# A change to a kernel

A Trainium2 kernel in raw Bass. Each change is traced through the code before it is run; then its result is given, and at the end why.

## The inputs

From the reference program:

~~~python
kernel_name = 'mk_xattn_ffn_d2_seqx_r8_a9e6c0'
~~~

The reference program's inputs, by name, type and shape:

~~~text
x: float32 [32, 128, 128]
ctx_1024: float32 [32, 120, 128]
mask_BxS2_bk0: bool [32, 120]
mask_1x1xSxS2_ik0: int32 [1, 1, 128, 120]
L0_xattn_ln_x_w: float32 [128]
L0_xattn_ln_x_b: float32 [128]
L0_xattn_ln_l_w: float32 [128]
L0_xattn_ln_l_b: float32 [128]
L0_xattn_Wq: float32 [128, 512]
L0_xattn_Wkv: float32 [128, 1024]
L0_xattn_q_scale: float32 [64]
L0_xattn_k_scale: float32 [64]
L0_xattn_Wo: float32 [512, 128]
L0_xattn_ln_o_w: float32 [128]
L0_xattn_ln_o_b: float32 [128]
L0_ffn_Wm: float32 [1536, 128]
L0_ffn_Wp: float32 [128, 1536]
L0_ffn_Wc1: float32 [32, 128]
L0_ffn_Wc2: float32 [1536, 32]
L1_xattn_w_q: float32 [128, 128]
L1_xattn_w_k: float32 [128, 128]
L1_xattn_w_v: float32 [128, 128]
L1_xattn_w_o: float32 [128, 128]
L1_ffn_g1: float32 [128]
L1_ffn_Wq: float32 [128, 128]
L1_ffn_Wdkv: float32 [128, 64]
L1_ffn_Wuk: float32 [64, 128]
L1_ffn_Wuv: float32 [64, 128]
L1_ffn_Wo: float32 [128, 128]
L1_ffn_g2: float32 [128]
L1_ffn_gate_w: float32 [128, 8]
L1_ffn_w1: float32 [8, 128, 256]
L1_ffn_w2: float32 [8, 256, 128]
~~~

## The kernel

This version passes the check below. Parts that the changes do not touch are left out, as marked.

~~~python
from contextlib import ExitStack, contextmanager
import concourse.bass as bass
from concourse import mybir
ALU = mybir.AluOpType
ACT = mybir.ActivationFunctionType
AX = mybir.AxisListType
F32 = mybir.dt.float32
BF16 = mybir.dt.bfloat16
I32 = mybir.dt.int32
U32 = mybir.dt.uint32
U8 = mybir.dt.uint8
P = 128
# ... lines 13 to 25 left out
def wait(eng, sem, value):
    if isinstance(value, int) and value <= 0:
        return
    eng.wait_ge(sem, value)
# ... lines 30 to 32 left out
    def sem(name):
        given.append(nc.alloc_semaphore(f"{phase}_{name}"))
        return given[-1]
# ... lines 36 to 38 left out
def mega_kernel(nc, x_in, ctx_in, ctxT_in, keep_in, qk_mask_in, cols_in, lnow_in, lnob_in, wq0_in, wkv0_in, wo0_in,
# ... lines 40 to 42 left out
    with ctx:
        def sb(name, shape, dt=F32, stack=ctx):
            return stack.enter_context(nc.sbuf_tensor(name, shape, dt))
# ... lines 46 to 75 left out
        router = dict(same_entry=sb("same_entry", [P, P]), earlier=sb("earlier", [P, P]), history=sb("history", [P, Q4]),
                      maskT=sb("maskT", [P, 3, P]), done=sb("done", [P, 1], I32), wc1=ffn_weights["wc1"], wc2=ffn_weights["wc2"],
                      pooledT=pooledT)
        search = search_tiles(sb)
# ... lines 80 to 84 left out
        l0_ffn(nc, "ffn", psum, X, X2, X3, *moments_of, ident, ones, ffn_weights, router, shared, True)
        attention16(nc, "l1", True, psum, X2, X2, *moments_of, ident, ident_bf, cols, l1_weights, mla_weights, shared, ctxT_in, None,
                    router, search)
# ... lines 88 to 91 left out
        moe(nc, "moe", psum, X2, X3, stats6, mean, rms, mhalf, small, ident, ones, cols, moe_weights, out, router, search)
        flag = nc.values_load(router["done"][0:1, 0:1], min_val=0, max_val=1)
        with nc.If(flag == 0):
            nc.all_engine_barrier()
            l0_ffn(nc, "ffn_again", psum, X, X2, X3, *moments_of, ident, ones, ffn_weights, router, shared, False)
# ... lines 97 to 112 left out
def there(n):
    return not isinstance(n, int) or 0 <= n < B
def l0_attention(nc, psum, X, stats6, mean, rstd, mhalf, small, ident, ident_bf, ones, cols,
# ... lines 116 to 120 left out
    with ExitStack() as sems, ExitStack() as st:
        def sb(name, shape, dt=F32):
            return st.enter_context(nc.sbuf_tensor(name, shape, dt))
        sem = sems.enter_context(signals(nc, "l0"))
# ... lines 125 to 158 left out
        with nc.Block() as block:
            @block.sync
            def _(sp):
# ... lines 162 to 170 left out
                sp.dma_start(lnow[:, :], lnow_in.broadcast_to([P, D])).then_inc(weights_loaded, 16)
                sp.dma_start(lnob[:, :], lnob_in.broadcast_to([P, D])).then_inc(weights_loaded, 16)
# ... lines 173 to 200 left out
            def _(dve):
# ... lines 202 to 219 left out
                for r in (0, 64):
                    dve.tensor_scalar(keep_row[r:r + 1, :, 0:C], keep8[r:r + 1, :].rearrange("a (b c) -> a b c", b=B), 1.0, -NEG_MAX,
                                      ALU.subtract, ALU.mult)
# ... lines 223 to 242 left out
        names = ("ln_made ln_turned kvT_made squared qT_scaled q_proj q_copied kc_proj kc_copied kl_proj kl_copied vc_proj vc_copied "
                 "vl_proj vl_copied ss_summed ss_ready norm_inverted normed qT_turned qT_copied kcT_turned kcT_copied "
                 "klT_turned klT_copied y_stats y_aggr y_var_ready y_inverted y_normed y_weighted y_biased x_added "
                 "x_stats all_scales keep_copied projected projection_taken").split()
# ... lines 247 to 251 left out
        sum_repeated, r_turned, r_copied, pv_done, out_scaled = (
            by_unit(n) for n in ("sum_repeated", "r_turned", "r_copied", "pv_done", "out_scaled"))
# ... lines 254 to 270 left out
        with nc.Block() as block:
            @block.tensor
            def _(pe):
# ... lines 274 to 292 left out
                def turn_kc(m):
                    if there(m):
                        wait(pe, s["normed"], m + 1)
                        wait(pe, s["kc_copied"], min(m + 2, B) if isinstance(m, int) else m + 2)
# ... lines 297 to 299 left out
                def turn_q(m):
                    if there(m):
                        wait(pe, s["normed"], m + 1)
                        wait(pe, s["kl_copied"], min(m + 2, B) if isinstance(m, int) else m + 2)
# ... lines 304 to 323 left out
                def scores(n, u, par):
                    if there(n):
# ... lines 326 to 331 left out
                        for r in range(2):
                            pe.matmul(psum[:, 2 * u + r, 0:2 * K], first_row[64 * r:64 * r + 64, :],
                                      keep_now[par][64 * r:64 * r + 64, :].unsqueeze(1).broadcast_to([64, 2, K]),
# ... lines 335 to 348 left out
                def turn_probs1(n, u):
                    if there(n):
# ... lines 351 to 353 left out
                        else:
                            wait(pe, out_scaled[0], n + 1)
# ... lines 356 to 381 left out
                def project(n):
                    if there(n):
                        wait(pe, out_scaled[1], n + 1)
                        for c in range(4):
                            mm = pe.matmul(psum[:, 5, 0:D], outT[:, c, :], wo[:, c, :], start=(c == 0), stop=(c == 3))
                        mm.then_inc(s["projected"], 1)
# ... lines 388 to 410 left out
            def _(act):
# ... lines 412 to 421 left out
                def make_kvT(m):
                    if there(m):
# ... lines 424 to 426 left out
                        act.activation(kvT[:, 0:C], psum[:, 6, 0:C], ACT.Identity, bias=LNX_B, scale=LNX_W)
                        act.activation(kvT[:, C:K], psum[:, 6, P:2 * P], ACT.Identity, bias=LNL_B,
# ... lines 429 to 451 left out
                def exponentials(n, u):
                    if there(n):
# ... lines 454 to 457 left out
                        for h in range(4):
                            e = act.activation(probs[u][:, h, :], psum[:, 2 * u + h // 2, (h % 2) * K:(h % 2 + 1) * K], ACT.Exp,
                                               bias=n_max[u][:, h:h + 1], accum_out=sums[u][:, h:h + 1])
# ... lines 461 to 466 left out
                def copy_sums(n, u):
                    if there(n):
                        wait(act, r_turned[u], n + 1)
                        wait(act, out_scaled[1 - u], n if u == 0 else n + 1)
                        act.copy(r_spread[:, :, :], psum[:, 4, 0:2 * P].rearrange("p (b q) -> p b q", b=2)).then_inc(r_copied[u], 1)
                def take_projection(n):
                    if there(n):
                        wait(act, s["projected"], n + 1)
# ... lines 475 to 495 left out
            def _(dve):
                def norm_inputs(m):
                    if there(m):
                        if isinstance(m, int) and m >= FIRST:
                            wait(dve, s["all_scales"], 2 * ((m - FIRST) // CHUNK + 1))
                        wait(dve, s["ln_turned"], m)
                        dve.tensor_scalar(ln_x[:, :], row(X, m), mean[:, entries(m)], rstd[:, entries(m)], ALU.subtract, ALU.mult)
                        dve.tensor_scalar(ln_c[0:C, :], row(CT[0:C], m), mean_c[0:C, entries(m)], rstd_c[0:C, entries(m)],
                                          ALU.subtract, ALU.mult).then_inc(s["ln_made"], 1)
# ... lines 505 to 530 left out
                def invert_sums(n, u):
                    if there(n):
# ... lines 533 to 537 left out
                        dve.tensor_copy(r_wide[u][:, :, :].rearrange("p (j r) w -> p j r w", r=2),
                                        r_sums[u][:, :].rearrange("p (r j) -> p j r", r=2).unsqueeze(3).broadcast_to([P, 2, 2, HD])
# ... lines 540 to 545 left out
                def scale_out(n, u):
                    if there(n):
                        wait(dve, pv_done[u], n + 1)
                        wait(dve, r_copied[u], n + 1)
                        if u == 0:
                            wait(dve, s["projected"], n)
                        dve.tensor_tensor(outT[:, 2 * u:2 * u + 2, :], psum[:, 5, 0:256].rearrange("p (b q) -> p b q", b=2),
                                          r_spread[:, :, :], ALU.mult).then_inc(out_scaled[u], 1)
# ... lines 554 to 562 left out
                def y_normalize(n):
                    if there(n):
                        wait(dve, s["y_inverted"], n + 1)
                        wait(dve, s["y_weighted"], n)
                        dve.tensor_scalar(y_norm[:, :], y[:, :], y_moment[:, 0:1], y_rstd[:, :], ALU.subtract,
# ... lines 568 to 590 left out
            def _(pool):
# ... lines 592 to 596 left out
                def norm_qk(m):
                    if there(m):
# ... lines 599 to 601 left out
                        pool.tensor_tensor(qkn[:, :, :].rearrange("p a (h d) -> p (a h) d", d=HD),
                                           qk[:, :, :].rearrange("p a (h d) -> p (a h) d", d=HD),
                                           r_norm[:, :].unsqueeze(2).broadcast_to([P, 3 * H, HD]), ALU.mult).then_inc(s["normed"], 1)
# ... lines 605 to 624 left out
                def later_scales(n):
                    if isinstance(n, int) and -2 < n <= 2:
# ... lines 627 to 643 left out
def l0_ffn(nc, phase, psum, X, X2, XN, stats6, mean, rstd, mhalf, small, ident, ones, weights, router, shared, first_only):
    with ExitStack() as sems, ExitStack() as st:
        def sb(name, shape, dt=F32):
            return st.enter_context(nc.sbuf_tensor(f"{phase}_{name}", shape, dt))
        wm, wp, wc1, wc2 = (weights[k] for k in ("wm", "wp", "wc1", "wc2"))
        same_entry, earlier, history, maskT, done, pooledT = (
            router[k] for k in ("same_entry", "earlier", "history", "maskT", "done", "pooledT"))
# ... lines 651 to 678 left out
        ffn_step(nc, phase, psum, bufs, X, X, X2, XN, stats6, mean, (rstd, small, mhalf), wm, wp, None, pooledT, ident, None, 1,
                 constants, router, shared)
# ... lines 681 to 686 left out
def make_constants(pool, router, shared, zeroed, selected):
    same_entry, earlier = router["same_entry"], router["earlier"]
    own_rows, pairs, own_slots, ONE, bias = (shared[k] for k in ("own_rows", "row_pairs", "own_slots", "ONE", "mla_bias"))
# ... lines 690 to 692 left out
    pool.memset(bias[:, 0, :], 0.0).then_inc(zeroed, 1)
# ... lines 694 to 700 left out
    pool.affine_select(out=bias[:, 0, :], in_=bias[:, 0, :], compare_op=ALU.is_ge, fill=-1e9, base=0,
# ... lines 702 to 729 left out
    for bias in (shared["l1_bias"], shared["mla_bias"]):
        for b in range(1, 4):
            for c in range(4):
                r = (c + b) % 4
                pool.wait_ge(selected, n)
                pool.tensor_copy(bias[32 * r:32 * r + 32, b, :], bias[32 * c:32 * c + 32, 0, :]).then_inc(selected, 1)
                n += 1
def moments(dve, stats6, mean, small, step):
    m_even, v_even, m_odd, v_odd = (stats6[:, :, i] for i in (1, 2, 4, 5))
    dve.tensor_tensor(small[:, 0, :], m_even, m_odd, ALU.add)
    dve.tensor_tensor(small[:, 1, :], m_even, m_odd, ALU.subtract)
# ... lines 741 to 747 left out
def entries(n, count=1):
    return slice(n, n + count) if isinstance(n, int) else bass.ds(n, count)
# ... lines 750 to 757 left out
def ffn_step(nc, phase, psum, bufs, SRC, X, X2, XN, stats6, mean, scales, wm, wp, maskT, pooledT, ident, done, step,
             constants=None, router=None, shared=None):
# ... lines 760 to 762 left out
    with ExitStack() as sems, ExitStack() as st:
        sem = sems.enter_context(signals(nc, f"{phase}_step{step}"))
# ... lines 765 to 851 left out
        if scales:
            @block.gpsimd
            def _(pool):
                inverse_roots(pool, rstd, scales[1][:, 0, :], scales[2], slice(GB, B)).then_inc(all_scales, 1)
                if constants:
                    constants(pool, router, shared, zeroed, selected)
        @block.vector
        def _(dve):
            def load_in(g):
                wait(dve, in_turned, g)
                for b in range(GB):
# ... lines 863 to 866 left out
                    else:
                        i = dve.tensor_scalar(zn[:, b, :], src, mean[:, entries(n)], rstd[:, entries(n)], ALU.subtract, ALU.mult)
                i.then_inc(in_ready, 1)
            def activate(g, f):
# ... lines 871 to 875 left out
                else:
                    active = maskT[:, f % 3, entries(g * GB + (f // 3) * B, GB)].unsqueeze(2).broadcast_to([P, GB, P])
# ... lines 878 to 920 left out
def route(nc, phase, psum, pooledT, wc1, wc2, same_entry, earlier, history, maskT, done, ident, ones, flag, step):
    with ExitStack() as sems, ExitStack() as st:
        def sb(name, shape, dt=F32):
            return st.enter_context(nc.sbuf_tensor(f"{phase}_{name}_{step}", shape, dt))
        sem = sems.enter_context(signals(nc, f"{phase}_route{step}"))
# ... lines 926 to 962 left out
        def _(pe):
            with where_not_done(pe, flag):
# ... lines 965 to 971 left out
                def total_trials(round_):
                    pe.wait_ge(counted, round_ + 2)
                    pe.matmul(psum[:, 2, 0:3], same_entry[:, :], count[:, :], start=True, stop=True).then_inc(totalled, 1)
                with pe.Fori(0, DIGITS // UNROLL) as i:
                    for k in range(UNROLL):
                        total_trials(i * UNROLL + k)
                total_trials(DIGITS)
# ... lines 979 to 991 left out
        def _(dve):
# ... lines 993 to 997 left out
            with where_not_done(dve, flag):
# ... lines 999 to 1012 left out
                def count_trials(base, trials, round_):
                    dve.tensor_tensor(trial[:, 0:trials], found[:, :].broadcast_to([P, trials]), bits[:, 0:trials],
# ... lines 1015 to 1035 left out
                then(dve.memset(bits[:, 0:1], 1))
                count_trials(at[0], 1, DIGITS)
                at[0] += 3
                then(dve.memset(digit[:, :], 0.0))
                then(dve.tensor_tensor(threshold[:, :], found[:, :].bitcast(F32), sign[:, :], ALU.mult))
                then(dve.tensor_scalar(equal[:, :], logits[:, :], threshold[:, :], None, ALU.is_equal, ALU.add, accum_out=count[:, 1:2]))
                dve.tensor_scalar(hit[:, :], logits[:, :], threshold[:, :], None, ALU.is_gt, ALU.add,
                                  accum_out=count[:, 0:1]).then_inc(counted, 1)
                dve.wait_ge(totalled, DIGITS + 3)
                dve.tensor_scalar(need[:, :], total, -1.0, float(F_ITER), ALU.mult, ALU.add)
                then(dve.tensor_copy(offset[:, :], psum[:, 3, 0:1]))
                then(dve.memset(u[:, :], 1.0))
                then(dve.tensor_tensor_scan(rank[:, :], u[:, :], equal[:, :], offset[:, :], ALU.mult, ALU.add))
                then(dve.scalar_tensor_tensor(equal[:, :], rank[:, :], need[:, :], equal[:, :], ALU.is_le, ALU.mult))
                then(dve.tensor_tensor(chosen[:, :], hit[:, :], equal[:, :], ALU.add))
                then(dve.tensor_tensor(combined[:, :], history[:, :], chosen[:, :], ALU.max))
                then(dve.tensor_tensor(hit[:, :], combined[:, :], history[:, :], ALU.subtract))
                then(dve.tensor_copy(history[:, :], combined[:, :]))
                dve.tensor_scalar(combined[:, :], hit[:, :], 1.0, None, ALU.mult, ALU.add, accum_out=count[:, 0:1]).then_inc(mask_ready, 1)
                dve.wait_ge(mask_turned, 1)
                dve.tensor_copy(maskT[:, :, :], psum[:, 5, 0:3 * P].rearrange("p (j c) -> p j c", j=3))
                then(dve.tensor_scalar(novelty[:, :], psum[:, 6, 0:1], 1.0 / (B * F_ITER), None, ALU.mult))
                then(dve.tensor_scalar(little[:, :], novelty[:, :], 0.7, None, ALU.is_lt))
                then(dve.tensor_copy(done[:, :], little[:, :]))
ROUNDS = 8
UNIT = 4.0 ** (1 - ROUNDS)
def search_tiles(sb):
# ... lines 1063 to 1069 stand in the diff
                final_count=sb("final_count", [P, 2]), offset=sb("offset", [P, 1]), need=sb("need", [P, 1]),
                novelty=sb("novelty", [P, 1]), little=sb("little", [P, 1], I32))
def first_trials(dve, t):
    for d in range(3):
        dve.memset(t["bias"][:, d:d + 1], 0.5 * UNIT - (d + 1))
    dve.memset(t["per_unit"][:, :], UNIT)
    return dve.memset(t["below4"][:, :], 2.0 * UNIT)
def run_round_steps(eng, body):
    for n in range(-2, 4):
        body(n, n % 2, n // 2)
    with eng.Fori(0, ROUNDS - 2) as i:
        body(2 * i + 4, 0, i + 2)
        body(2 * i + 5, 1, i + 2)
    for n in range(2 * ROUNDS, 2 * ROUNDS + 2):
        body(n, n % 2, n // 2)
    with eng.Fori(0, B // 2 - 3 - ROUNDS) as i:
        body(2 * i + 2 * ROUNDS + 2, 0, i + ROUNDS + 1)
        body(2 * i + 2 * ROUNDS + 3, 1, i + ROUNDS + 1)
    for n in range(B - 4, B + 2):
        body(n, n % 2, n // 2)
def attention16(nc, kind, l1, psum, XI, XO, stats6, mean, rstd, mhalf, small, ident, ident_bf, cols,
                weights, joined_from, shared, ctxT_in, moe_weights, router, search):
    H, HD = 16, 8
    K = C if l1 else P
    G1 = cols[:, 6:7]
    steps = run_round_steps if router else lambda eng, body: run_steps(eng, lambda n, par: body(n, par, None))
    with ExitStack() as sems, ExitStack() as st:
        def sb(name, shape, dt=F32):
            return st.enter_context(nc.sbuf_tensor(f"{kind}_{name}", shape, dt))
        sem = sems.enter_context(signals(nc, kind))
        wq, wk, wv, wo = (weights[k] for k in ("wq", "wk", "wv", "wo"))
        V, ONE, own_slots, joined = (shared[k] for k in ("V", "ONE", "own_slots", "joined"))
        bias = shared["l1_bias" if l1 else "mla_bias"]
# ... lines 1103 to 1108 left out
        with nc.Block() as block:
            if joined_from:
                @block.tensor
                def _(pe):
                    pe.matmul(psum[0:32, 0, 0:B], router["wc1"][:, :], router["pooledT"][:, :], start=True, stop=True).then_inc(z_done, 1)
                    pe.transpose(psum[0:LAT, 6, 0:D], joined_from["wdkv"][:, :], ident[:, :]).then_inc(w_turned, 1)
                    pe.wait_ge(z_taken, 1)
                    for q in range(4):
                        mm = pe.matmul(psum[32 * q:32 * q + 32, 1, 0:Q4], search["zr"][:, :], router["wc2"][:, q * Q4:(q + 1) * Q4],
                                       start=True, stop=True)
                    mm.then_inc(logits_done, 1)
                    pe.wait_ge(w_copied, 1)
                    pe.matmul(psum[:, 7, 0:D], shared["wdkvT"][:, :], joined_from["wk"][:, :], start=True, stop=True)
                    pe.matmul(psum[:, 7, D:2 * D], shared["wdkvT"][:, :], joined_from["wv"][:, :], start=True, stop=True).then_inc(w_joined, 1)
                    pe.wait_ge(counted_first, 1)
                    pe.matmul(psum[:, 2, 0:1], router["same_entry"][:, :], search["count"][:, 0:1], start=True, stop=True).then_inc(totalled_first, 1)
                @block.scalar
                def _(act):
                    act.wait_ge(z_done, 1)
                    act.activation(search["zr"][:, :], psum[0:32, 0, 0:B], ACT.Relu).then_inc(z_taken, 1)
                    act.wait_ge(w_turned, 1)
                    act.copy(shared["wdkvT"][:, :], psum[0:LAT, 6, 0:D]).then_inc(w_copied, 1)
                    act.wait_ge(w_joined, 1)
                    act.copy(joined[:, :, :], psum[:, 7, 0:2 * D].rearrange("p (w d) -> p w d", w=2))
            @block.vector
            def _(dve):
                moments(dve, stats6, mean, small, step)
                dve.tensor_scalar(small[:, 0, :], small[:, 3, :], LN_EPS, None, ALU.add).then_inc(var_ready, 1)
                if not l1:
                    dve.tensor_scalar(small[:, 1, :], small[:, 3, :], 1.0 + RMS_EPS, RMS_EPS * LN_EPS, ALU.mult,
                                      ALU.add).then_inc(var_ready, 1)
                if router:
                    t = search
# ... lines 1142 to 1147 stand in the diff
                    dve.tensor_scalar(t["hit"][:, :], t["logits"][:, :], 0.0, None, ALU.is_ge, ALU.add,
                                      accum_out=t["count"][:, 0:1]).then_inc(counted_first, 1)
                    dve.wait_ge(totalled_first, 1)
                    dve.tensor_scalar(t["positive"][:, :], psum[:, 2, 0:1], float(F_ITER), None, ALU.is_ge).then_inc(search_step, 1)
                    dve.wait_ge(search_step, 2)
                    dve.tensor_scalar(t["sign"][:, :], t["positive"][:, :], 2.0, -1.0, ALU.mult, ALU.add).then_inc(search_step, 1)
                    dve.tensor_scalar(t["wanted"][:, :], t["positive"][:, :], float(4 * F_ITER - 2 * F_FULL - 2),
                                      float(F_FULL - 2 * F_ITER + 2), ALU.mult, ALU.add)
                    dve.wait_ge(search_step, 3)
                    dve.tensor_scalar(t["u"][:, :], t["logits"][:, :], t["sign"][:, :], 0.0, ALU.mult, ALU.max).then_inc(search_step, 1)
                    dve.wait_ge(search_step, 4)
                    dve.tensor_scalar(t["bits"][:, :], t["u"][:, :].bitcast(I32), 15, 0xFFFF, ALU.logical_shift_right,
                                      ALU.bitwise_and).then_inc(search_step, 1)
                    dve.wait_ge(search_step, 5)
                    dve.tensor_copy(t["key"][:, :], t["bits"][:, :]).then_inc(search_step, 1)
                    dve.wait_ge(search_step, 6)
                    dve.tensor_scalar(t["bits"][:, :], t["u"][:, :].bitcast(I32), 0x7FFF, None, ALU.bitwise_and).then_inc(search_step, 1)
                    dve.wait_ge(search_step, 7)
                    dve.tensor_scalar(t["low"][:, :], t["bits"][:, :], 1.0, None, ALU.add)
            @block.gpsimd
            def _(pool):
                pool.wait_ge(var_ready, 1 if l1 else 2)
                inverse_roots(pool, rstd, small[:, 0, :], mhalf, slice(0, FIRST))
                if not l1:
                    inverse_roots(pool, scale, small[:, 1, :], mhalf, slice(0, FIRST))
        centred = sb("centred", [P, D])
        zn = sb("zn16", [P, D])
# ... lines 1175 to 1186 left out
        z_turned = sem("z_turned")
        z_copied = sem("z_copied")
        x_out_made = sem("x_out_made")
        scales_made = sem("scales_made")
        qkv_proj = sem("qkv_proj")
        q_copied = sem("q_copied")
        k_copied = sem("k_copied")
        v_copied = sem("v_copied")
        q_spread = sem("q_spread")
        scored = sem("scored")
        max_a_taken = sem("max_a_taken")
        max_b_taken = sem("max_b_taken")
        b_shifted = sem("b_shifted")
        a_exp_done = sem("a_exp_done")
        b_exp_done = sem("b_exp_done")
        turned = [sem(f"turned{g}") for g in range(4)]
        copied = [sem(f"copied{g}") for g in range(4)]
        multiplied = [sem(f"multiplied{g}") for g in range(4)]
        sums_inverted = sem("sums_inverted")
        out_scaled = sem("out_scaled")
        projected = sem("projected")
        projection_added = sem("projection_added")
        x_stats = sem("x_stats")
        c_loaded = [sem(f"c_loaded{i}") for i in range(2)]
        moe_weights_loaded = sem("moe_weights_loaded")
        tried = sem("tried")
        totalled = sem("totalled")
# ... lines 1214 to 1219 stand in the diff
            return router and (not isinstance(k, int) or 0 <= k < 2 * ROUNDS)
        def copy_input(eng, m):
            if there(m):
                wait(eng, z_turned, m + 1)
                wait(eng, qkv_proj, m)
                if l1:
                    eng.tensor_copy(zT[:, :], psum[:, 7, 0:P]).then_inc(z_copied, 1)
                else:
                    eng.tensor_scalar(zT[:, :], psum[:, 7, 0:P], G1, None, ALU.mult).then_inc(z_copied, 1)
        def copy_group(copy, eng, n, g):
            if there(n):
                wait(eng, turned[g], n + 1)
                wait(eng, multiplied[g], n)
                copy(probsT[0:K, g, :, :], psum[0:K, 4 + g % 2, :].rearrange("k (j q) -> k j q", j=4)).then_inc(copied[g], 1)
        def copy_values(copy, eng, m, par):
            if there(m):
                wait(eng, k_copied, m + 1)
                wait(eng, multiplied[3], m - 1)
                placed = V[par][0:K, :].rearrange("k (s c) -> k s c", s=4)[:, :, 0:P].rearrange("k s (t w) -> k s t w", w=32)
                copy(placed[:, :, :, 0:HD],
                     psum[0:K, 7, 3 * P:4 * P].rearrange("k (s t d) -> k s t d", s=4, d=HD)).then_inc(v_copied, 1)
        with nc.Block() as block:
            @block.tensor
            def _(pe):
                def turn_input(m):
                    if there(m):
# ... lines 1246 to 1260 left out
                def scores(n, par):
                    if there(n):
# ... lines 1263 to 1267 left out
                        for b in range(4):
                            for c in range(4):
                                rows = slice(32 * ((c + b) % 4), 32 * ((c + b) % 4) + 32)
                                pe.matmul(psum[32 * c:32 * c + 32, b, 0:4 * K], ident_bf[rows, rows],
                                          bias[rows, b, :].unsqueeze(1).broadcast_to([32, 4, K]),
                                          start=True, stop=False, skip_group_check=True)
                        for s in range(4):
                            for t in range(4):
                                mm = pe.matmul(psum[:, t, s * K:(s + 1) * K], QX[par][32 * t:32 * t + 32, s, :],
                                               kT[par][32 * t:32 * t + 32, :], start=False, stop=(s == 3),
                                               skip_group_check=True)
                        mm.then_inc(scored, 1)
                def turn_group(n, par, g):
                    if there(n):
                        wait(pe, a_exp_done if g < 2 else b_exp_done, n + 1)
                        wait(pe, copied[(g + 2) % 4], n if g < 2 else n + 1)
                        for j in range(4):
                            tr = pe.transpose(psum[0:K, 4 + g % 2, j * P:(j + 1) * P], probs[par][:, 4 * g + j, :], ident[:, :])
                        tr.then_inc(turned[g], 1)
                def multiply_v(n, par, g):
                    if there(n):
                        wait(pe, copied[g], n + 1)
                        if g == 0:
                            wait(pe, v_copied, n + 1)
                            wait(pe, projection_added, n)
                        for tile in range(4):
                            pe.matmul(psum[32 * tile:32 * tile + 32, 6, 0:P], V[par][0:K, g * P + 32 * tile:g * P + 32 * tile + 32],
                                      probsT[0:K, g, tile, :], start=(g == 0), stop=(g == 3), skip_group_check=True)
                        for tile in range(4):
                            mm = pe.matmul(psum[32 * tile:32 * tile + 32, 6, P:2 * P], ONE[0:K, 32 * g:32 * g + 32],
                                           probsT[0:K, g, tile, :], start=False, stop=(g == 3), skip_group_check=True)
                        mm.then_inc(multiplied[g], 1)
                def project(n):
                    if there(n):
                        wait(pe, out_scaled, n + 1)
# ... lines 1303 to 1320 stand in the diff
                    multiply_v(n - 1, 1 - par, 2)
                    multiply_v(n - 1, 1 - par, 3)
                    scores(n + 1, 1 - par)
                    turn_group(n, par, 0)
                steps(pe, body)
            @block.scalar
            def _(act):
                def copy_q(m):
                    if there(m):
                        wait(act, qkv_proj, m + 1)
                        wait(act, q_spread, m)
                        act.mul(qT[:, :], psum[:, 7, P:2 * P], float(HD) ** -0.5).then_inc(q_copied, 1)
                def copy_k(m, par):
                    if there(m):
                        wait(act, qkv_proj, m + 1)
                        wait(act, scored, m - 1)
                        act.copy(kT[par][:, :], psum[:, 7, 2 * P:2 * P + K]).then_inc(k_copied, 1)
                def exp_a(n, par):
                    if there(n):
                        wait(act, max_a_taken, n + 1)
                        wait(act, turned[1], n - 1)
                        for h in range(8):
                            e = act.activation(probs[par][:, h, :], psum[:, h // 4, (h % 4) * K:(h % 4 + 1) * K], ACT.Exp,
                                               bias=n_max[par][:, h:h + 1])
                        e.then_inc(a_exp_done, 1)
                def exp_b(n, par):
                    if there(n):
                        wait(act, b_shifted, n + 1)
                        act.activation(probs[par][:, 8:16, :], probs[par][:, 8:16, :], ACT.Exp).then_inc(b_exp_done, 1)
                def try_number(k, d):
# ... lines 1351 to 1356 stand in the diff
                            c.then_inc(tried, 1)
                def body(n, par, k):
                    copy_q(n + 1)
                    copy_group(act.copy, act, n - 1, 2)
                    copy_k(n + 1, 1 - par)
                    exp_b(n, par)
                    if router and par == 1:
                        try_number(k, 1)
                    copy_group(act.copy, act, n, 0)
                    if router and par == 1:
                        try_number(k, 2)
                    exp_a(n + 1, 1 - par)
                    if router and par == 0:
                        try_number(k, 0)
                steps(act, body)
            @block.vector
            def _(dve):
                def max_a(n, par):
                    if there(n):
                        wait(dve, scored, n + 1)
                        dve.tensor_reduce(n_max[par][:, 0:8].rearrange("p (c j) -> p c j", c=2),
                                          psum[:, 0:2, 0:4 * K].rearrange("p c (j k) -> p c j k", k=K), AX.X, ALU.max,
                                          negate=True).then_inc(max_a_taken, 1)
                def max_b(n, par):
                    if there(n):
                        wait(dve, scored, n + 1)
# ... lines 1383 to 1385 left out
                def shift_b(n, par):
                    if there(n):
                        wait(dve, max_b_taken, n + 1)
                        wait(dve, turned[3], n - 1)
                        wait(dve, turned[2], n - 1)
                        dve.tensor_tensor(probs[par][:, 8:16, :].rearrange("p (c j) k -> p c j k", c=2),
                                          psum[:, 2:4, 0:4 * K].rearrange("p c (j k) -> p c j k", k=K),
                                          n_max[par][:, 8:16].rearrange("p (c j) -> p c j", c=2).unsqueeze(3).broadcast_to([P, 2, 4, K]),
                                          ALU.add).then_inc(b_shifted, 1)
                def invert_sums(n):
                    if there(n):
                        wait(dve, multiplied[3], n + 1)
                        wait(dve, out_scaled, n)
                        dve.reciprocal(r_sums[:, :], psum[:, 6, P:2 * P]).then_inc(sums_inverted, 1)
                def scale_out(n):
                    if there(n):
                        wait(dve, sums_inverted, n + 1)
                        wait(dve, projected, n)
                        dve.tensor_tensor(outT[:, :], psum[:, 6, 0:P], r_sums[:, :], ALU.mult).then_inc(out_scaled, 1)
                def add_projection(n):
                    if there(n):
                        wait(dve, projected, n + 1)
                        if not l1:
                            wait(dve, x_out_made, n + 1)
                        dve.tensor_tensor(row(XO, n), psum[:, 6, 2 * P:3 * P], row(XO, n), ALU.add).then_inc(projection_added, 1)
                def take_stats(n):
# ... lines 1412 to 1463 stand in the diff
            def _(pool):
                def centre(m):
                    if there(m):
                        wait(pool, z_made, m)
                        if not l1:
                            wait(pool, x_out_made, m)
                        pool.tensor_tensor(centred[:, :], row(XI, m), mean[:, entries(m)].broadcast_to([P, D]),
                                           ALU.subtract).then_inc(x_centred, 1)
                def norm_input(m):
                    if there(m):
                        wait(pool, x_centred, m + 1)
                        wait(pool, z_turned, m)
                        pool.tensor_tensor(zn[:, :], centred[:, :], (rstd if l1 else scale)[:, entries(m)].broadcast_to([P, D]),
                                           ALU.mult).then_inc(z_made, 1)
                def norm_output(m):
                    if there(m) and not l1:
                        wait(pool, x_centred, m + 1)
                        pool.tensor_tensor(row(XO, m), centred[:, :], rstd[:, entries(m)].broadcast_to([P, D]),
                                           ALU.mult).then_inc(x_out_made, 1)
                def spread_q(m, par):
                    if there(m):
                        wait(pool, q_copied, m + 1)
# ... lines 1486 to 1491 stand in the diff
                        inverse_roots(pool, rstd, small[:, 0, :], mhalf, some).then_inc(scales_made, 1)
                        if not l1:
                            inverse_roots(pool, scale, small[:, 1, :], mhalf, some).then_inc(scales_made, 1)
                    if isinstance(n, int) and n == 2:
                        pool.wait_ge(scales_made, 4 if l1 else 8)
                def body(n, par, k):
                    centre(n + 1)
# ... lines 1499 to 1504 stand in the diff
                @block.sync
                def _(sp):
                    for tile, src in moe_weights:
                        sp.dma_start(tile[...], src).then_inc(moe_weights_loaded, 16)
                    sp.wait_ge(moe_weights_loaded, 16 * len(moe_weights))
            if l1:
                @block.sync
                def _(sp):
                    def load(m, par):
                        wait(sp, qkv_proj, m - 1)
                        sp.dma_start(cT[par][:, :], ctxT_in[entries(m)].rearrange("a d t -> (a d) t")).then_inc(c_loaded[par], 16)
                    load(0, 0)
                    load(1, 1)
                    with sp.Fori(0, B // 2 - 1) as i:
                        load(2 * i + 2, 0)
                        load(2 * i + 3, 1)
def moe(nc, phase, psum, X2, X3, stats6, mean, rms, mhalf, small, ident, ones, cols, weights, out, router, search):
    NE, HID, HALVES = 8, 256, 2
    G2 = cols[:, 7:8]
    N = GB * P
    with ExitStack() as sems, ExitStack() as st:
        def sb(name, shape, dt=F32):
            return st.enter_context(nc.sbuf_tensor(f"{phase}_{name}", shape, dt))
        sem = sems.enter_context(signals(nc, phase))
        w1, w2, gate = (weights[k] for k in ("w1", "w2", "gate"))
        index = sb("index", [P, NE])
# ... lines 1531 to 1579 left out
        with nc.Block() as block:
            @block.tensor
            def _(pe):
# ... lines 1583 to 1611 left out
                def total_ends():
                    pe.wait_ge(ends_counted, 1)
                    pe.matmul(psum[:, 7, 0:1], router["same_entry"][:, :], search["final_count"][:, 0:1], start=True, stop=True)
                    pe.matmul(psum[:, 7, 1:2], router["earlier"][:, :], search["final_count"][:, 1:2], start=True,
                              stop=True).then_inc(ends_totalled, 1)
                def total_gain():
                    pe.wait_ge(gain_counted, 1)
                    pe.matmul(psum[:, 7, 2:3], ones[:, :], search["count"][:, 0:1], start=True, stop=True).then_inc(gain_totalled, 1)
                def body(g, par, final=False):
                    for i in range(NC_):
# ... lines 1622 to 1624 left out
                        if router and isinstance(g, int) and g == 0 and i == 9:
                            total_ends()
                        if router and final and i == 1:
# ... lines 1628 to 1670 left out
            def _(dve):
# ... lines 1672 to 1678 left out
                def choose(g):
# ... lines 1680 to 1688 left out
                    dve.tensor_tensor(margin[:, :], best[:, :, 0], best[:, :, 1], ALU.subtract).then_inc(s["margin_done"], 1)
# ... lines 1690 to 1710 left out
                def find_threshold():
                    t = search
                    i = t["ints"]
                    dve.tensor_copy(i[:, 0:1], t["high"][:, :])
                    then(dve.tensor_scalar(t["low_found"][:, :], t["below4"][:, :], -0.0625, -0.5, ALU.mult, ALU.add))
# ... lines 1716 to 1719 left out
                def count_ends():
                    t = search
# ... lines 1722 to 1726 left out
                def rank_equals():
                    t = search
# ... lines 1729 to 1732 left out
                def choose_channels():
                    t = search
                    then(dve.scalar_tensor_tensor(t["rank"][:, :], t["rank"][:, :], t["need"][:, :], t["equal"][:, :], ALU.is_le, ALU.mult))
                    then(dve.tensor_tensor(t["chosen"][:, :], t["hit"][:, :], t["rank"][:, :], ALU.add))
                def count_gain():
                    t = search
                    then(dve.tensor_tensor(t["rank"][:, :], router["history"][:, :], t["chosen"][:, :], ALU.max))
                    then(dve.tensor_tensor(t["hit"][:, :], t["rank"][:, :], router["history"][:, :], ALU.subtract))
                    dve.tensor_scalar(t["rank"][:, :], t["hit"][:, :], 1.0, None, ALU.mult, ALU.add,
                                      accum_out=t["count"][:, 0:1]).then_inc(gain_counted, 1)
                def end_or_not():
                    t = search
# ... lines 1745 to 1747 left out
                    then(dve.tensor_copy(router["done"][:, :], t["little"][:, :]))
                def body(g, par, final=False):
                    for e in range(NE):
# ... lines 1751 to 1754 left out
                        dve.tensor_tensor(prod[e % 2][:, :, :], psum[:, 5 + e % 2, :].rearrange("p (b d) -> p b d", b=GB),
                                          combine[par][:, :, e:e + 1].broadcast_to([P, GB, D]), ALU.mult).then_inc(weighted[e], 1)
# ... lines 1757 to 1762 left out
                        if router and isinstance(g, int) and g == 0:
# ... lines 1764 to 1773 left out
                        if router and final and e == 2:
# ... lines 1775 to 1850 left out
~~~

## The check

Each version is built for the chip and then run in the instruction-level simulator with its race detector on. The run must end, and the outputs must be finite and agree with the reference within bounds. A version can fail by a data race, a semaphore race, a deadlock, NaN or inf, wrong values, a read of memory that it has not written, or a refusal by the build. The simulator fills memory that was never written with NaN and refuses most reads of bytes that still belong to an earlier tile.

## Change 1, to the kernel above

~~~diff
--- before.py
+++ after.py
@@ -1063,7 +1063,7 @@
     return dict(zr=sb("zr", [32, B]), logits=sb("logits", [P, Q4]), u=sb("u", [P, Q4]), bits=sb("bits", [P, Q4], I32),
                 key=sb("key", [P, Q4]), low=sb("low", [P, Q4]), low_here=sb("low_here", [P, Q4]), above=sb("above", [P, Q4]),
                 tried=sb("tried", [P, 3, Q4], BF16), count=sb("count", [P, 3]), totals=sb("totals", [P, 12]), digit4=sb("digit4", [P, 1]),
-                offsets=sb("offsets", [P, 3]), bias=sb("trial_bias", [P, 3]), below4=sb("below4", [P, 1]), per_unit=sb("per_unit", [P, 1]),
+                offsets=sb("offsets", [P, 3]), bias=sb("trial_bias", [P, 3]), below=sb("below", [P, 1]), below4=sb("below4", [P, 1]), four=sb("four", [P, 1]), per_unit=sb("per_unit", [P, 1]),
                 positive=sb("positive", [P, 1]), sign=sb("sign", [P, 1]), wanted=sb("wanted", [P, 1]), high=sb("high", [P, 1]),
                 ints=sb("ints", [P, 4], I32), low_found=sb("low_found", [P, 1]), threshold=sb("threshold", [P, 1]),
                 hit=sb("hit", [P, Q4]), equal=sb("equal", [P, Q4]), rank=sb("rank", [P, Q4]), chosen=sb("chosen", [P, Q4]),
@@ -1142,6 +1142,7 @@
                     for d in range(3):
                         dve.memset(t["offsets"][:, d:d + 1], -(d + 1.0))
                     first_trials(dve, t)
+                    dve.memset(t["four"][:, :], 4.0)
                     dve.wait_ge(logits_done, 1)
                     dve.tensor_copy(t["logits"][:, :], psum[:, 1, 0:Q4]).then_inc(search_step, 1)
                     dve.wait_ge(search_step, 1)
@@ -1214,6 +1215,9 @@
         digit_read = sem("digit_read")
         trials_ready = sem("trials_ready")
         halved = sem("halved")
+        below_made = sem("below_made")
+        bias_made = sem("bias_made")
+        below4_made = sem("below4_made")
         def row(T, n):
             return T[:, entries(n), :].rearrange("p a d -> p (a d)")
         def round_there(k):
@@ -1303,18 +1307,18 @@
                         pe.matmul(psum[:, 6, 2 * P:3 * P], outT[:, :], wo[:, :], start=True, stop=True).then_inc(projected, 1)
                 def total_trials(k, n):
                     if round_there(k):
+                        wait(pe, projection_added, n)
                         wait(pe, tried, k + 1)
-                        wait(pe, out_scaled, n + 1)
                         pe.matmul(psum[:, 6, 3 * P:3 * P + 12], router["same_entry"][:, :],
                                   search["count"][:, :].unsqueeze(2).broadcast_to([P, 3, 4]), start=True, stop=True).then_inc(totalled, 1)
                 def body(n, par, k):
                     turn_group(n - 1, 1 - par, 3)
                     turn_input(n + 1)
-                    if router and par == 0:
-                        total_trials(k - 1, n - 2)
                     project(n - 2)
                     turn_group(n - 1, 1 - par, 2)
                     project_qkv(n + 1, 1 - par)
+                    if router and par == 0:
+                        total_trials(k - 1, n - 1)
                     multiply_v(n - 1, 1 - par, 0)
                     multiply_v(n - 1, 1 - par, 1)
                     turn_group(n, par, 1)
@@ -1351,6 +1355,8 @@
                     if round_there(k):
                         if d == 0:
                             wait(act, trials_ready, k)
+                            if isinstance(k, int) and k == ROUNDS:
+                                wait(act, halved, 4)
                         c = act.activation(search["tried"][:, d, :], search["key"][:, :], ACT.Sign, bias=search["bias"][:, d:d + 1],
                                            scale=search["per_unit"][:, :], accum_out=search["count"][:, d:d + 1])
                         if d == 2:
@@ -1412,52 +1418,39 @@
                     if there(n):
                         wait(dve, projection_added, n + 1)
                         dve.bn_stats(row(stats6, n), row(XO, n)).then_inc(x_stats, 1)
-                def read_digit(k, n):
+                def read_digit(k):
                     if round_there(k):
-                        wait(dve, projected, n + 1)
                         wait(dve, totalled, k + 1)
+                        wait(dve, below_made, k)
                         dve.tensor_scalar(search["totals"][:, :], psum[:, 6, 3 * P:3 * P + 12], search["wanted"][:, :], None, ALU.is_ge,
                                           ALU.add, accum_out=search["digit4"][:, :]).then_inc(digit_read, 1)
-                def next_trials(k):
-                    if round_there(k):
-                        t = search
-                        wait(dve, trials_ready, k)
-                        wait(dve, digit_read, k + 1)
-                        dve.tensor_scalar(t["bias"][:, :], t["offsets"][:, :], t["below4"][:, :], t["digit4"][:, :], ALU.add, ALU.subtract)
-                        dve.tensor_scalar(t["per_unit"][:, :], t["per_unit"][:, :], 4.0, None, ALU.mult)
-                        i = dve.tensor_scalar(t["below4"][:, :], t["below4"][:, :], t["digit4"][:, :], 4.0, ALU.subtract, ALU.mult)
-                        if isinstance(k, int) and k == ROUNDS - 1:
-                            i.then_inc(halved, 1)
-                            second_half()
-                        else:
-                            i.then_inc(trials_ready, 1)
                 def second_half():
                     t = search
+                    dve.wait_ge(trials_ready, ROUNDS)
+                    dve.tensor_scalar(t["high"][:, :], t["below4"][:, :], -0.0625, 0.5, ALU.mult, ALU.add).then_inc(halved, 1)
                     dve.wait_ge(halved, 1)
-                    dve.tensor_scalar(t["high"][:, :], t["below4"][:, :], -0.0625, 0.5, ALU.mult, ALU.add).then_inc(halved, 1)
-                    dve.wait_ge(halved, 2)
                     dve.scalar_tensor_tensor(t["low_here"][:, :], t["key"][:, :], t["high"][:, :], t["low"][:, :], ALU.is_equal,
                                              ALU.mult).then_inc(halved, 1)
                     dve.tensor_scalar(t["above"][:, :], t["key"][:, :], t["high"][:, :], 65536.0, ALU.is_gt, ALU.mult).then_inc(halved, 1)
-                    dve.wait_ge(halved, 4)
+                    dve.wait_ge(halved, 3)
                     dve.tensor_tensor(t["key"][:, :], t["low_here"][:, :], t["above"][:, :], ALU.add)
-                    first_trials(dve, t).then_inc(trials_ready, 1)
+                    first_trials(dve, t).then_inc(halved, 1)
                 def body(n, par, k):
                     copy_input(dve, n + 1)
                     copy_group(dve.tensor_copy, dve, n - 1, 3)
-                    if router and par == 0:
-                        read_digit(k - 1, n - 2)
                     add_projection(n - 2)
                     max_b(n, par)
                     take_stats(n - 2)
-                    if router and par == 0:
-                        next_trials(k - 1)
                     shift_b(n, par)
                     copy_group(dve.tensor_copy, dve, n, 1)
                     copy_values(dve.tensor_copy, dve, n + 1, 1 - par)
                     invert_sums(n - 1)
+                    if router and par == 0:
+                        read_digit(k - 1)
                     scale_out(n - 1)
                     max_a(n + 1, 1 - par)
+                    if router and par == 0 and isinstance(k, int) and k == ROUNDS:
+                        second_half()
                 steps(dve, body)
                 dve.wait_ge(x_stats, B)
             @block.gpsimd
@@ -1486,6 +1479,20 @@
                         wait(pool, scored, m - 1)
                         pool.tensor_tensor(QX[par][:, :, :], qT[:, :].unsqueeze(1).broadcast_to([P, 4, P]),
                                            own_slots[:, :].unsqueeze(2).broadcast_to([P, 4, P]), ALU.mult).then_inc(q_spread, 1)
+                def next_trials(k):
+                    if round_there(k):
+                        t = search
+                        wait(pool, digit_read, k + 1)
+                        wait(pool, trials_ready, k)
+                        if isinstance(k, int) and k == ROUNDS:
+                            wait(pool, halved, 4)
+                        pool.tensor_tensor(t["below"][:, :], t["below4"][:, :], t["digit4"][:, :], ALU.subtract).then_inc(below_made, 1)
+                        wait(pool, below_made, k + 1)
+                        pool.tensor_tensor(t["bias"][:, :], t["offsets"][:, :], t["below"][:, :].broadcast_to([P, 3]), ALU.add).then_inc(bias_made, 1)
+                        wait(pool, bias_made, k + 1)
+                        pool.tensor_tensor(t["below4"][:, :], t["below"][:, :], t["four"][:, :], ALU.mult).then_inc(below4_made, 1)
+                        wait(pool, below4_made, k + 1)
+                        pool.tensor_tensor(t["per_unit"][:, :], t["per_unit"][:, :], t["four"][:, :], ALU.mult).then_inc(trials_ready, 1)
                 def later_scales(n):
                     if isinstance(n, int) and n < 2:
                         some = slice(FIRST + 7 * (n + 2), FIRST + 7 * (n + 3))
@@ -1499,6 +1506,8 @@
                     norm_output(n + 1)
                     norm_input(n + 1)
                     spread_q(n + 1, 1 - par)
+                    if router and par == 0:
+                        next_trials(k - 1)
                     later_scales(n)
                 steps(pool, body)
             if moe_weights:
~~~

### Trace

1. Hunks in order.
- `search_tiles`: adds `below` and `four`, both [P, 1] F32.
- First DVE block: adds `dve.memset(t["four"][:, :], 4.0)`.
- Semaphores: adds `below_made`, `bias_made`, `below4_made`.
- PE: `total_trials` waits `projection_added` instead of `out_scaled`. It moves behind `project_qkv`, with argument n - 1. It writes PSUM bank 6, columns 384:396.
- ACT: `try_number` gains `wait(act, halved, 4)` for integer k == ROUNDS.
- DVE: `read_digit` drops its `projected` wait, gains `below_made`, and moves behind `invert_sums`. `next_trials` leaves DVE. `second_half` moves to the end of the body and its `halved` counts change.
- Pool: `next_trials` as four `tensor_tensor` operations on `below`, `bias`, `below4`, `per_unit`.

2. Trips. `run_round_steps` with ROUNDS = 8 gives n = -2..3 with k = -1..1, then a loop with n = 4..15, k = 2..7. Next come integers n = 16, 17 with k = 8, then a loop from n = 18, k = 9, then integers from B - 4. The line setting B is left out. The slice `FIRST + 7*(n+3)` and the sixteen rounds fit B = 32, so the last even step is n = 32, k = 16. `read_digit`, `total_trials` and `next_trials` receive k - 1, so 0 at n = 2 and 15 at n = 32. Round 16 is refused by `0 <= k < 2 * ROUNDS`.

3. PE bank 6, step n = 2. Order is `project(0)`, `project_qkv(3)`, `total_trials(0, 1)`, `multiply_v(1, ..., 0)`. `total_trials` waits `projection_added` >= 1, which `add_projection(0)` gives in DVE body 2. Is any DVE access to bank 6 open then? The next ones are `invert_sums(1)`, which waits `multiplied[3]` >= 2, and `read_digit(0)` behind it. PE reaches that count only after both `total_trials` and all of `multiply_v(1)`. No overlap.

4. What touches bank 6 while `read_digit` reads it? After `multiply_v(n-1, ..., 3)` PE goes to `scores` (banks 0-3), `turn_group` (banks 4, 5), `turn_input` (reader uses bank 7), then `project(n-1)`, held by `wait(pe, out_scaled, n + 1)` at value n. That increment is on `scale_out(n-1)`, issued behind `read_digit` on DVE. The Trainium skill's PSUM page states that VectorE queues are strict FIFO, and its Vector page says a next op not held can start earlier. Could the read outlive `scale_out`? A 12-column read before a 128-column op on one in-order pipeline cannot end later. The dropped `projected` wait is thus replaced by `multiplied[3]` from `invert_sums`, which stands in front.

5. Do the totals survive? `multiply_v` follows with start=True at columns 0:128. The PSUM page says a first matmul clears bits over bank and quadrants, not data. Columns 384:396 are addressed by none of `multiply_v` (0:256) or `project` (256:384), so the data stays. The reverse hazard: the start=True of `total_trials` would ruin an open accumulation. `multiply_v(n-2)` ended in the previous body, the projection was already added, and the g = 0 matmul of n - 1 comes later. The `ONE` matmuls with start=False find bits cleared by the g = 0 start in the same quadrant. Closed.

6. `count`. ACT writes `count[:, d]` and increments `tried` at d == 2. PE waits `tried` >= k + 1. ACT's next write waits `trials_ready` >= k + 1, which pool raises after `digit_read` k + 1, which follows `totalled` k + 1. Ordered both ways.

7. `digit4`. DVE writes it with `digit_read`. Pool reads it once, in the `below` operation, incrementing `below_made`. The next `read_digit` waits `below_made` >= k, for k = 1 the value 1. Both directions are held; k = 0 needs none.

8. Pool chain, k = 0: `below` = `below4` - `digit4`, wait `below_made` 1; `bias` = `offsets` + `below`, wait `bias_made` 1; `below4` = `below` * 4, wait `below4_made` 1; `per_unit` * 4, `trials_ready` 1. The GPSIMD page warns only of partitions that a different core wrote, and here each lane stays in its partition, with waits besides. All operands are SBUF F32, so no PSUM rule is met. `broadcast_to([P, 3])` has the form used for `mean`. The values equal the removed formulas: offsets + below4 - digit4, and (below4 - digit4) * 4. For k = 1, `below` is rewritten after `trials_ready` 1, so its readers have ended.

9. ACT reads `bias` and `per_unit` for round k while pool could write them? Pool waits `digit_read` k + 1, downstream of `tried` k + 1, which is on ACT's last read. ACT round k + 1 waits the last pool increment. Closed.

10. First writes. `four`, `offsets`, `bias`, `per_unit`, `below4` are written by DVE in the first `nc.Block()`; pool and ACT (`bias`, `per_unit`) read them in the next block. The same crossing carries pool's `rstd`. `below` is written by pool before its reads.

11. Half change. DVE body 16: `read_digit(7)` raises `digit_read` to 8, then pool's `next_trials(7)` raises `trials_ready` to 8. `second_half` waits 8 and makes `high` (`halved` 1), `low_here` and `above` (2, 3), waits 3, writes `key`, and `first_trials` raises 4. ACT's `try_number(8, 0)` at n = 16 has integer k, waits `trials_ready` 8 and `halved` 4. So it cannot read the old `bias` or `key`. `key` is rewritten after `tried` 8, already behind `digit_read` 8.

12. Pool's own guard `isinstance(k, int) and k == ROUNDS`: k = 8 reaches pool at n = 18, inside the second Fori, so k is not an int and the guard emits nothing. Does pool then race with the `first_trials` memsets? It waits `digit_read` >= 9. That needs `totalled` 9, hence `tried` 9, hence ACT's round 8 behind `halved` 4. The order exists without the guard. `trials_ready` 8 alone would not do, but both waits are present. Closed by `wait(pool, digit_read, k + 1)`.

13. Cycles at body 16. ACT's wait is last in its body, behind `exp_a(17)`, which needs `max_a_taken` 18 from `max_a(17)`, issued before `second_half`. `max_a(17)` needs `scores(17)`, whose QX comes from `spread_q(17)`, ahead of `next_trials` on pool, and whose kT comes from `copy_k(17)`, ahead of the try. DVE's `read_digit(7)` needs `totalled` 8, so `tried` 8, issued in ACT body 15. PE needs `projection_added` 15 from `add_projection(14)` in DVE body 16, ahead of `invert_sums(15)`. No edge points backwards. In loop trips (n = 8) the same edges hold with k = 4.

14. End. Round 15: PE at n = 32 waits `projection_added` 31, from `add_projection(30)` in the same body. Pool leaves the final `below4` for `find_threshold` in the later phase. Each new semaphore has one incrementing engine; `halved` counts to 4 only once. Memory growth is two [P, 1] tiles.

15. Weighing: no fault is met. The riskiest access is pool's rewrite of `bias` and `below4` in round 8, whose explicit guard is never emitted; it is closed by `wait(pool, digit_read, k + 1)` through ACT's `halved` wait. Next comes the later bank 6 read, closed by `wait(pe, out_scaled, n + 1)` in `project`. The forecast is a pass; what remains is unseen semaphore and register budgets.

Verdict before the run: it passes the check (chance of passing: 85 in 100).

### Result

The version passed the check.

## Why change 1 passed

A near version produced NaN or inf:

~~~text
NonfiniteError: l1_r_sums has 8192 nonfinite elements, 50%
~~~

From that version to this one:

~~~diff
--- before.py
+++ after.py
@@ -1306,6 +1306,7 @@
                         wait(pe, out_scaled, n + 1)
                         pe.matmul(psum[:, 6, 2 * P:3 * P], outT[:, :], wo[:, :], start=True, stop=True).then_inc(projected, 1)
-                def total_trials(k):
+                def total_trials(k, n):
                     if round_there(k):
+                        wait(pe, projection_added, n)
                         wait(pe, tried, k + 1)
                         pe.matmul(psum[:, 6, 3 * P:3 * P + 12], router["same_entry"][:, :],
@@ -1317,9 +1318,9 @@
                     turn_group(n - 1, 1 - par, 2)
                     project_qkv(n + 1, 1 - par)
+                    if router and par == 0:
+                        total_trials(k - 1, n - 1)
                     multiply_v(n - 1, 1 - par, 0)
                     multiply_v(n - 1, 1 - par, 1)
                     turn_group(n, par, 1)
-                    if router and par == 0:
-                        total_trials(k - 1)
                     multiply_v(n - 1, 1 - par, 2)
                     multiply_v(n - 1, 1 - par, 3)
~~~

The fragile place is PSUM bank 6, where `multiply_v` keeps one accumulation open over groups 0 to 3. `total_trials` writes `psum[:, 6, 3 * P:3 * P + 12]` with `start=True`. The deciding rule comes from the Trainium skill's PSUM page: a first matmul clears the written-bits of the whole bank in every quadrant it writes, and a later matmul without that flag overwrites where the bit is clear.

The near version called `total_trials` between groups 1 and 2. Group 2 then overwrote the sums at columns 128:256, and group 3 added to what group 2 had left. `ONE[0:K, 32 * g:32 * g + 32]` appears to give each group its own rows' sums, so the rows of groups 0 and 1 likely became zero. `dve.reciprocal(r_sums[:, :], ...)` then made inf there. Half of 128 × 128 elements is 8192, exactly the count in the message. The message names only `l1_r_sums`; the mechanism follows from the lines that differ.

Here the call stands before `multiply_v(n - 1, 1 - par, 0)`, so the clear precedes the group, and group 0's `start=True` leaves the data in 384:396 intact. At the earlier place, DVE may still be reading the projection in bank 6. `wait(pe, projection_added, n)` keeps PE off it, with the value that `multiply_v` group 0 also waits for. No run shows the version without that wait.

The trace in hindsight. The forecast was right. Step 5 decided it: the `start=True` of `total_trials` "would ruin an open accumulation", and the call comes before group 0. The near version's 8192 nonfinite elements fit that hazard. Step 3 covers the added wait: value 1 at n = 2, given by `add_projection(0)`. Recounted: rounds 0 to 15 are read at n = 2 to 32, `halved` reaches 4, and pool's integer guard meets k = 7 at n = 16 and an expression at n = 18, so it emits nothing. Step 2 inferred B = 32 from slices because its line is left out. Step 4 took `turn_input` as bank 7 from its reader, and step 14 named `find_threshold`, partly left out. The pass settles these simulator doubts; nothing was run on a chip.

To carry over. When a `start=True` matmul is moved among matmuls that accumulate in the same PSUM bank and quadrants, check that it falls outside every open group, even if its columns are disjoint, and that readers of that bank have finished at its new place.
